# A change to a kernel

A Trainium2 kernel in raw Bass. Each change is traced through the code before it is run; then its result is given, and at the end why.

## The kernel

This version passes the check below. Parts that the changes do not touch are left out, as marked.

~~~python
from contextlib import ExitStack
import concourse.bass as bass
from concourse import mybir
import numpy as np
ALU = mybir.AluOpType
ACT = mybir.ActivationFunctionType
AX = mybir.AxisListType
F32 = mybir.dt.float32
F16 = mybir.dt.float16
I32 = mybir.dt.int32
P = 128
NIMG, H, W, C = 8, 32, 32, 192
CA, CB = 128, 64
NTOK = NIMG * H * W
T = NTOK // P
TI = T // NIMG
# ... lines 17 to 26 left out
HID0 = sum(W0_WIDTHS)
# ... lines 28 to 32 left out
HEADS, DH = 12, 16
# ... lines 34 to 37 left out
class Count:
    def __init__(self, eng, sem):
        self.eng, self.sem, self.n = eng, sem, 0
# ... lines 41 to 45 left out
    def link(self, ins):
        self.mark(ins)
        self.wait()
# ... lines 49 to 53 left out
class Kit:
    def __init__(self, nc, ctx, tag):
        self.nc, self.ctx, self.tag = nc, ctx, tag
    def sb(self, name, shape, dt=F32):
        return self.ctx.enter_context(self.nc.sbuf_tensor(f"{self.tag}_{name}", shape, dt))
    def ps(self, name, shape=(P, 512), dt=F32):
        return self.ctx.enter_context(self.nc.psum_tensor(f"{self.tag}_{name}", list(shape), dt))
    def sem(self, name):
        sem = self.nc.alloc_semaphore(f"{self.tag}_{name}")
        USED.append(sem)
        return sem
def bc(ap, n):
    return ap.unsqueeze(2).to_broadcast([ap.shape[0], ap.shape[1], n])
# ... lines 67 to 81 left out
    ch.link(dve.scalar_tensor_tensor(out=var, in0=tmp, scalar=0.25, in1=var,
                                     op0=ALU.mult, op1=ALU.add))
def stage_offsets(nc, io, X, xn, st, ident, om, bias, grid, table):
    with ExitStack() as ctx:
# ... lines 86 to 112 left out
        def _(sp):
            def load(g, u):
                sp.dma_start(X[:, at(g * TI, TI), :], io["x"][at(g * TI * P, TI * P)]
                             .rearrange("(t p) c -> p t c", p=P)).then_inc(s_img[u], 16)
# ... lines 117 to 122 left out
            load(0, 0)
            load(1, 1)
# ... lines 125 to 135 left out
            load(2, 0)
            with sp.Fori(0, NIMG // 2 - 2) as i:
                for u in range(2):
                    sp.wait_ge(s_img[1 - u], 16 * (i + 1 + u))
                    load(2 * i + u + 3, 1 - u)
                    store(2 * i + u, u)
            sp.wait_ge(s_img[1], 16 * (NIMG // 2 - 1))
            load(NIMG - 1, 1)
            for g in range(NIMG - 4, NIMG):
                store(g, g % 2)
            for tab in s_tab:
                sp.wait_ge(tab, 1 + 4 * 16 * (NIMG // 2))
# ... lines 148 to 155 left out
        def _(dve):
# ... lines 157 to 214 left out
            with dve.Fori(0, NIMG // 2 - 1) as i:
# ... lines 216 to 219 left out
            image(NIMG - 1, 1, NIMG // 2 - 1, following=False)
            gather_conv(NIMG - 2, 0)
            gather_conv(NIMG - 1, 1)
        @block.scalar
        def _(act):
# ... lines 225 to 250 left out
            with act.Fori(0, NIMG // 2 - 1) as i:
# ... lines 252 to 255 left out
            image(NIMG - 1, 1, following=False)
            conv_low(NIMG - 2, 0)
            conv_low(NIMG - 1, 1)
        @block.tensor
        def _(pe):
# ... lines 261 to 272 left out
            def conv(g, u):
# ... lines 274 to 276 left out
                for j in range(TI):
                    o = j * 2 * NOM
                    for tap in range(K9):
                        ky, kx = tap // 3, tap % 3
                        first = j == 0 and tap == 0
                        for n, (pad, wt, cols) in enumerate(((pad_hi, w_a, 2), (pad_b, w_b, 2), (pad_lo, w_a, 1))):
# ... lines 283 to 288 left out
            with pe.Fori(0, NIMG // 2 - 1) as i:
# ... lines 290 to 293 left out
            image(NIMG - 1, 1)
            conv(NIMG - 2, 0)
            conv(NIMG - 1, 1)
class Corners:
# ... lines 298 to 301 left out
    def __init__(self, k, om, bias, grid, scratch, wts, idx):
        self.nc, self.om, self.bias, self.grid, self.wts, self.idx = k.nc, om, bias, grid, wts, idx
        N = T * K9
        self.flat = {n: scratch[:, i * N:(i + 1) * N] for i, n in enumerate(self.NAMES)}
        self.fl = scratch[:, len(self.NAMES) * N:].bitcast(I32)
        self.s_ch, self.s_z = k.sem("corners_chain"), k.sem("mask_logits")
        self.s_m, self.s_ready = k.sem("mask_ready"), k.sem("corners_ready")
# ... lines 309 to 313 left out
    def rows_and_weights(self, dve, ch, part):
# ... lines 315 to 340 left out
        ch.link(v.scalar_tensor_tensor(out=t, in0=f["by"], scalar=float(W), in1=f["bx"], op0=ALU.mult, op1=ALU.add))
# ... lines 342 to 347 left out
        for n, (y, x) in enumerate((("y0", "x0"), ("y0", "x1"), ("y1", "x0"), ("y1", "x1"))):
            last = v.tensor_tensor(self.wts[:, t0:t1, :, n], tk(f[y]), tk(f[x]), ALU.mult)
        ch.link(last)
def stage_deform(nc, io, om, bias, grid, scratch, table, Y, ones, ident, sums):
    with ExitStack() as ctx:
# ... lines 353 to 374 left out
        blocks = [list(range(4 * q, min(4 * q + 4, CONV_M))) for q in range(BANKS)]
# ... lines 376 to 475 left out
        def _(pe):
# ... lines 477 to 482 left out
            def turn(t, u, banks):
                for q in banks:
# ... lines 485 to 487 left out
                    for j, m in enumerate(blocks[q]):
# ... lines 489 to 531 left out
def stage_batchnorm(nc, io, X, Y, sums, st):
    with ExitStack() as ctx:
        k = Kit(nc, ctx, "bn")
        par = k.sb("par", [P, 3, C])
        mean, var, scale, shift = (k.sb(n, [P, 1, C]) for n in ("mean", "var", "scale", "shift"))
        s_in, s_ch, s_var, s_sd = k.sem("loaded"), k.sem("dve_chain"), k.sem("variance_ready"), k.sem("std_ready")
        s_mul, s_z, s_gelu, s_add = k.sem("scaled"), k.sem("normalised"), k.sem("gelu_done"), k.sem("added")
        s_aff = k.sem("scale_shift_ready")
        block = ctx.enter_context(nc.Block())
        GRP = 8
        @block.sync
        def _(sp):
            for n, name in enumerate(("gamma", "beta", "conv_b")):
                sp.dma_start(par[:, n, :], io[name].to_broadcast([P, C])).then_inc(s_in, 16)
        @block.vector
        def _(dve):
            v, ch = nc.vector, Count(dve, s_ch)
            m, q, sc, sh = mean[:, 0], var[:, 0], scale[:, 0], shift[:, 0]
            dve.wait_ge(s_in, 48)
            ch.link(v.tensor_scalar(m, sums[:, 0:C], 1.0 / NTOK, None, ALU.mult))
            ch.link(v.tensor_scalar(q, sums[:, C:2 * C], 1.0 / NTOK, None, ALU.mult))
            ch.link(v.tensor_tensor(sc, m, m, ALU.mult))
            ch.link(v.tensor_tensor(q, q, sc, ALU.subtract))
            ch.link(v.tensor_scalar(q, q, 0.0, 1e-5, ALU.max, ALU.add))
            dve.sem_inc(s_var, 1)
            ch.link(v.tensor_tensor(sh, m, par[:, 2], ALU.add))
            ch.link(v.tensor_tensor(sh, par[:, 2], sh, ALU.subtract))
            dve.wait_ge(s_sd, 1)
            ch.link(v.reciprocal(q, q))
            ch.link(v.tensor_tensor(sc, q, par[:, 0], ALU.mult))
            ch.link(v.tensor_tensor(sh, sh, sc, ALU.mult))
            ch.link(v.tensor_tensor(sh, sh, par[:, 1], ALU.add))
            dve.sem_inc(s_aff, 1)
            def scaled(g):
                y = Y[:, at(g * GRP, GRP), :]
                v.tensor_tensor(y, y, scale[:].to_broadcast([P, GRP, C]), ALU.mult).then_inc(s_mul, 1)
            def add_back(g):
                dve.wait_ge(s_gelu, g + 1)
                x = X[:, at(g * GRP, GRP), :]
                v.tensor_tensor(x, x, Y[:, at(g * GRP, GRP), :], ALU.add).then_inc(s_add, 1)
            def stats(g):
                dve.wait_ge(s_add, g + 1)
                for j in range(GRP):
                    v.bn_stats(st[:, at(g * GRP + j), :], X[:, at(g * GRP + j), :])
            G = T // GRP
            scaled(0)
            scaled(1)
            with dve.Fori(2, G) as g:
                scaled(g)
                add_back(g - 2)
                stats(g - 2)
            for g in (G - 2, G - 1):
                add_back(g)
                stats(g)
        @block.gpsimd
        def _(pool):
            pool.wait_ge(s_aff, 1)
            with pool.Fori(0, T // GRP) as g:
                pool.wait_ge(s_mul, g + 1)
                y = Y[:, at(g * GRP, GRP), :]
                nc.gpsimd.tensor_tensor(y, y, shift[:].to_broadcast([P, GRP, C]), ALU.add).then_inc(s_z, 1)
        @block.scalar
        def _(act):
            act.wait_ge(s_var, 1)
            nc.scalar.activation(var[:, 0], var[:, 0], ACT.Sqrt).then_inc(s_sd, 1)
            with act.Fori(0, T // GRP) as g:
                act.wait_ge(s_z, g + 1)
                y = Y[:, at(g * GRP, GRP), :]
                nc.scalar.activation(y, y, ACT.Gelu).then_inc(s_gelu, 1)
PIECE = 768
def split_parts(srcs, hi, lo):
    for c in range(0, hi.shape[1], PIECE):
        d = min(c + PIECE, hi.shape[1])
        yield [(src[:, c:d], p0) for src, p0 in srcs], hi[:, c:d], lo[:, c:d]
def split_up(src, wa_h, wa_l, wbb, wbl):
    yield from split_parts([(src[0:CA], 0)], wa_h, wa_l)
    yield from split_parts([(src[CA:C], 0), (src[CA:C], CB)], wbb, wbl[0:CB])
def split_down(src, hi, lo):
    step = PIECE // C
    for n in range(0, src.shape[0] // P, step):
        m = min(n + step, src.shape[0] // P)
# ... lines 613 to 621 stand in the diff
    def load(self, sp, begin=0, end=None):
        for n, (srcs, hi, lo) in list(enumerate(self.parts))[begin:end]:
            if n >= self.NB:
                sp.wait_ge(self.s_done, n - self.NB + 1)
            for src, p0 in srcs:
                rows = src.shape[0]
                dst = self.buf[p0:p0 + rows, n % self.NB, 0:hi.shape[1]]
# ... lines 629 to 639 stand in the diff
            pool.wait_ge(self.s_hi, n + 1)
            rows = lo.shape[0]
            v.tensor_tensor(lo, self.buf[0:rows, r, 0:w], hi[0:rows], ALU.subtract).then_inc(self.s_done, 1)
def stage_route(nc, io, tag, X, st, xh, xl, xb, comb_t, ident, eps, router, nexp, topk, parts, halves, shared_bias=None):
    with ExitStack() as ctx:
        k = Kit(nc, ctx, tag)
        RING = 4
        NR = router.shape[1]
        mean, rstd, tmp = k.sb("mean", [P, T]), k.sb("rstd", [P, T]), k.sb("tmp", [P, T])
        xd = k.sb("xd", [P, RING, C])
        RSCALE = 64.0
        rf = k.sb("rf", [P, 2, NR])
        rs = k.sb("rs", [P, 2, 2, NR], F16)
        prob = k.sb("prob", [P, T, LG])
        rest = k.sb("rest", [P, T, LG])
        top = k.sb("top", [P, T, 8])
        red = k.sb("red", [P, T])
        sgb = k.sb("sgb", [P, 1])
        comb = rest
        combt = k.sb("combt", [LG, NTOK])
        NC = nexp + (shared_bias is not None)
        weights = Splitter(k, parts)
        ps_t = [k.ps(f"t{i}") for i in range(RING)]
        ps_l = k.ps("logits", [P, T * 2 * LG])
        s_w, s_ch = k.sem("router_loaded"), k.sem("dve_chain")
        s_var, s_sd, s_xd = k.sem("variance_ready"), k.sem("std_ready"), k.sem("tile_normalised")
        s_tp, s_hi, s_lo, s_log = k.sem("transposed"), k.sem("hi_ready"), k.sem("lo_ready"), k.sem("logits_ready")
        s_comb, s_ct, s_cc, s_st = k.sem("comb_ready"), k.sem("comb_turned"), k.sem("comb_copied"), k.sem("comb_stored")
        s_rs, s_part = k.sem("router_split"), k.sem("lo_logits_copied")
        s_sub, s_exp, s_sgb = k.sem("logits_shifted"), k.sem("exp_done"), k.sem("bias_loaded")
        s_half = k.sem("halves_cleared")
        block = ctx.enter_context(nc.Block())
        @block.sync
        def _(sp):
            sp.dma_start(rf[:, 0], router[0:CA]).then_inc(s_w, 16)
            sp.dma_start(rf[0:CB, 1], router[CA:C]).then_inc(s_w, 16)
            sp.dma_start(rf[CB:P, 1], router[CA:C]).then_inc(s_w, 16)
            if shared_bias is not None:
                sp.dma_start(sgb[:], shared_bias.to_broadcast([P, 1])).then_inc(s_sgb, 16)
            weights.load(sp)
            sp.wait_ge(s_cc, 1 + T // RING)
            sp.dma_start(comb_t[0:NC], combt[0:NC, :]).then_inc(s_st, 16)
            sp.wait_ge(s_st, 16)
        @block.gpsimd
        def _(pool):
            for half in halves:
                nc.gpsimd.memset(half, 0.0).then_inc(s_half, 1)
            pool.wait_ge(s_half, len(halves))
            weights.split(pool)
        @block.vector
        def _(dve):
            v, ch = nc.vector, Count(dve, s_ch)
            finish_stats(v, ch, st, mean[:], rstd[:], tmp[:], eps)
            dve.sem_inc(s_var, 1)
            dve.wait_ge(s_sd, 1)
            ch.link(v.reciprocal(rstd[:], rstd[:]))
            dve.wait_ge(s_w, 48)
            ch.link(v.tensor_scalar(rf[:], rf[:], RSCALE, None, ALU.mult))
            ch.link(v.tensor_copy(rs[:, :, 0], rf[:]))
            ch.link(v.tensor_tensor(rs[:, :, 1], rf[:], rs[:, :, 0], ALU.subtract))
            dve.sem_inc(s_rs, 1)
            def normalise(t, r):
                m, s = mean[:, at(t)], rstd[:, at(t)]
                v.tensor_scalar(xd[:, r, :], X[:, at(t), :], m, s, ALU.subtract, ALU.mult).then_inc(s_xd, 1)
            def low(t, r):
                dve.wait_ge(s_hi, t + 1)
                cols = at(t * P, P)
                v.tensor_tensor(xl[:, cols], ps_t[r][:, 0:P], xh[:, cols], ALU.subtract)
                v.tensor_tensor(xb[CB:P, cols], ps_t[r][CB:P, P:2 * P], xb[CB:P, cols], ALU.subtract).then_inc(s_lo, 1)
            SKEW = 3
            for t in range(RING):
                normalise(t, t)
                if t >= SKEW:
                    low(t - SKEW, t - SKEW)
            with dve.Fori(1, T // RING) as q:
                for r in range(RING):
                    normalise(RING * q + r, r)
                    low(RING * q + r - SKEW, (r - SKEW) % RING)
            for t in range(T - SKEW, T):
                low(t, t % RING)
# ... lines 720 to 723 left out
            ch.link(v.tensor_reduce(red[:], prob[:, :, 0:nexp], AX.X, ALU.max))
            ch.link(v.tensor_tensor(prob[:, :, 0:nexp], prob[:, :, 0:nexp], bc(red[:], nexp), ALU.subtract))
# ... lines 726 to 747 left out
            ch.link(v.tensor_reduce(red[:], comb[:, :, 0:nexp], AX.X, ALU.add))
            ch.link(v.reciprocal(red[:], red[:]))
            if shared_bias is not None:
# ... lines 751 to 754 left out
                ch.link(v.tensor_tensor(red[:], red[:], tmp[:], ALU.mult))
            ch.link(v.tensor_tensor(comb[:, :, 0:nexp], comb[:, :, 0:nexp], bc(red[:], nexp), ALU.mult))
# ... lines 757 to 809 left out
def stage_ffn(nc, tag, X, xh, xl, xb, comb_t, up, gate, down, loads, func, st=None, out=None):
    with ExitStack() as ctx:
        k = Kit(nc, ctx, tag)
        NH, NL = down[0].shape[1], len(loads)
# ... lines 814 to 833 left out
        load_of = {blk: n for n, (_, blks) in enumerate(loads) for blk in blks}
        group_dmas = [sum(len(rows) for rows, _ in loads[q * CG:(q + 1) * CG]) for q in range(len(s_coef))]
        last_block = [loads[min((q + 1) * CG, NL) - 1][1][-1] for q in range(len(s_coef))]
        @block.sync
        def _(sp):
            sp.sem_inc(s_hf, HB)
            def load(i, q):
                tok = i % NCHUNK * CHUNK
                for n in range(q * CG, min((q + 1) * CG, NL)):
                    for e, r0, r1 in loads[n][0]:
                        sp.dma_start(coef[r0:r1, n, :], comb_t[e:e + 1, at(tok, CHUNK)].to_broadcast([r1 - r0, CHUNK]))\
                          .then_inc(s_coef[q], 16)
            for q in range(len(s_coef)):
                load(0, q)
            with sp.Fori(0, NCHUNK) as i:
                for q in range(len(s_coef)):
                    sp.wait_ge(s_hf, HB + i * NH + last_block[q] + 1)
                    load(i + 1, q)
# ... lines 852 to 859 left out
        def _(pe):
# ... lines 861 to 880 left out
            def expert(i, n):
                pe.wait_ge(s_hl, 1 + i * NH + n + 1)
                s = n % HB
                for j in range(TC):
# ... lines 885 to 887 left out
                    for m, (a, b) in enumerate(((hh, down[0]), (hh, down[1]), (hl, down[0]))):
# ... lines 889 to 964 left out
class Plan:
    def __init__(self, k):
        self.mean, self.rstd, self.nbias = (k.sb(n, [P, T]) for n in ("mean", "rstd", "nbias"))
        self.alpha = k.sb("alpha", [P, T])
        self.gate = k.sb("gates", [P, 2, T])
        self.slot, self.result = (k.sb(n, [P, 2, T], I32) for n in ("slots", "results"))
        self.ends = k.sb("region_ends", [P, E1], I32)
        self.expert, self.rows = (k.sb(n, [P, SLOT_CHUNKS], I32) for n in ("chunk_expert", "chunk_rows"))
NSH = HID1S // P
# ... lines 974 to 979 left out
class Hidden:
    def __init__(self, phase, chunk, par, n, k, res, buf=0):
        self.phase, self.chunk, self.par, self.n, self.k, self.res = phase, chunk, par, n, k, res % HRING
        self.buf = buf % XBUF
        self.routed = phase == 1
        self.narrow = self.routed and n == 1
# ... lines 986 to 1018 left out
def stage_moe(nc, io, X, st, xh, xl, xb, plan, gu, down_r, down_s, xrow, xs, ys, out):
    with ExitStack() as ctx:
# ... lines 1021 to 1047 left out
        before, count = k.sb("before", [P, E1, E1]), k.sb("count", [P, SLOT_CHUNKS, 1])
# ... lines 1049 to 1082 left out
        def rows_in(b):
            return b.phase == 0 and b.chunk + AHEAD_ROWS < NIMG
        def routes_in(b):
            return b.phase == 0 and b.chunk + AHEAD_ROUTE < NIMG
        @block.sync
        def _(sp):
# ... lines 1089 to 1103 left out
            for g in range(NIMG):
# ... lines 1105 to 1111 left out
                for a, dst in enumerate((xh, xb, xl)):
# ... lines 1113 to 1136 left out
            for i, sem in enumerate(s_sc):
# ... lines 1138 to 1189 left out
        def _(pe):
# ... lines 1191 to 1199 left out
            def logits(g, par, begin=False):
                pe.wait_ge(s_xt[g % 2], 48 * (g // 2 + 1))
                for j in range(TI):
                    o, cols = side_logits[par][:, j * NR:(j + 1) * NR], at((g * TI + j) * P, P)
                    terms = [(x, rs[:, b, s]) for x, b in ((xh, 0), (xl, 0), (xb, 1)) for s in range(2)]
                    for m, (x, r) in enumerate(terms):
                        last = nc.tensor.matmul(o, x[:, cols], r, start=(begin and j == 0 and m == 0),
                                                stop=(m == len(terms) - 1), skip_group_check=True)
                last.then_inc(s_log, 1)
            def ranks(g, par, begin=False):
                pe.wait_ge(s_mask, g + 1)
                nc.tensor.matmul(side_rank[par][:, 0:TI * E1], lower[:], mask[:].rearrange("p t e -> p (t e)"),
                                 start=begin, stop=False, skip_group_check=True)
# ... lines 1213 to 1238 left out
            def down(b):
# ... lines 1240 to 1250 left out
                for j in range(TC):
# ... lines 1252 to 1258 left out
                    end = b.n == (1 if b.routed else NSH - 1)
                    for m, (h, w) in enumerate(terms):
                        last = nc.tensor.matmul(o, h[:, b.res, tok], w, start=(b.n == 0 and j % 2 == 0 and m == 0),
                                                stop=(end and m == len(terms) - 1), skip_group_check=True)
# ... lines 1263 to 1345 left out
        def _(dve):
# ... lines 1347 to 1368 left out
            def first_max(x, m, out):
                pc.link(v.tensor_reduce(m, x, AX.X, ALU.max))
                pc.link(v.tensor_tensor(seen[:], x, bc(m, E1), ALU.is_equal))
                pc.link(v.tensor_tensor(seen[:], seen[:], order[:].to_broadcast([P, TI, E1]), ALU.mult))
                pc.link(v.tensor_reduce(rank_of[:], seen[:], AX.X, ALU.max))
                pc.link(v.tensor_tensor(out, seen[:], bc(rank_of[:], E1), ALU.is_equal))
# ... lines 1375 to 1401 left out
            def list_chunks():
                dve.wait_ge(s_slot, NIMG)
# ... lines 1404 to 1432 left out
                each = [P, T, E1]
                for ab in range(2):
                    lc.link(v.tensor_scalar(rank1[:, :, 0], plan.slot[:, ab], 1.0, None, ALU.add))
                    lc.link(v.tensor_tensor(moved, base0[:].to_broadcast(each), rank1[:].to_broadcast(each), ALU.is_le))
                    lc.link(v.tensor_tensor(moved, moved, move[:].to_broadcast(each), ALU.mult))
# ... lines 1438 to 1465 left out
                t = (b.chunk - PHASE_A) * TI + j
                x = X[:, at(t), :].rearrange("p o c -> p (o c)")
                dve.wait_ge(s_got[j], 32 * (b.chunk - PHASE_A + 1))
                v.scalar_tensor_tensor(out=x, in0=got[:, j, 0, :], scalar=plan.gate[:, 0, at(t)], in1=x,
                                       op0=ALU.mult, op1=ALU.add).then_inc(s_ca, 1)
                dve.wait_ge(s_ca, t + 1)
                v.scalar_tensor_tensor(out=x, in0=got[:, j, 1, :], scalar=plan.gate[:, 1, at(t)], in1=x,
                                       op0=ALU.mult, op1=ALU.add).then_inc(s_cb, 1)
            def step(b):
                ahead = b.later(2)
                if ahead is not None:
                    mult(ahead)
                ahead = b.later(1)
                if ahead is not None:
                    low(ahead)
                if rows_in(b) and b.n - 1 in ROWS_AT:
                    row_low(b.chunk + AHEAD_ROWS, ROWS_AT[b.n - 1])
                if b.phase == 0 and b.chunk == PHASE_A - 1 and b.n == 0:
                    list_chunks()
                if routes_in(b):
                    if b.n == 2:
                        choose(b.chunk + AHEAD_ROUTE, 1 - b.par)
                    if b.n == 4:
                        place(b.chunk + AHEAD_ROUTE, 1 - b.par)
                if b.phase == 2:
                    if b.n == 0:
                        dve.wait_ge(s_acc, 2 + b.chunk)
                    for j in TILES_AT[b.n]:
                        add_routed(b, j)
                if not b.routed and b.n == NSH - 1:
                    add_shared(b)
            for g in range(AHEAD_ROWS):
                for js in ROWS_AT.values():
                    row_low(g, js)
            choose(0, 0)
            first_two = [Hidden(0, 0, 0, n, n, n) for n in range(2)]
            for b in first_two:
                mult(b)
            low(first_two[0])
            place(0, 0)
            walk_hidden(dve, step)
            dve.wait_ge(s_hl, K_LAST + PHASE_A * NSH)
            dve.wait_ge(s_acc, 2 + NCHUNK)
def stage_attention(nc, io, X, st, ident, spare, parts, halves, xrow):
    with ExitStack() as ctx:
        k = Kit(nc, ctx, "att")
        RING, HALF = 4, CHUNK
        N = H * W
        HT = TI * HEADS
        mean, rstd, tmp, nbias = (k.sb(n, [P, T]) for n in ("mean", "rstd", "tmp", "nbias"))
        row = spare[:, 2 * N:2 * N + TI * ROW // 2].bitcast(F16).rearrange("p (t c) -> p t c", c=ROW)
        x16 = k.sb("x", [P, 2, 3, N], F16)
        QSCALE = 64.0
        wqh, wql = k.sb("wq_hi", [P, 2, C], F16), k.sb("wq_lo", [P, 2, C], F16)
        xd = k.sb("xd", [P, TI, C])
        val = spare[:, 0:2 * N].rearrange("p (b n) -> p b n", b=2)
        w, w2 = (spare[:, i * 4 * N:(i + 1) * 4 * N].rearrange("p (u b n) -> p u b n", u=2, b=2) for i in (1, 2))
        scr = k.sb("scr", [P, 2, HALF])
        pib = k.sb("pi_channels", [P, 2, 2, HALF])
        wq, wo, wos = k.sb("wq", [P, 2, C]), k.sb("wo", [P, 2, C]), k.sb("wos", [P, 2, C])
        hm, rm = k.sb("headmask", [P, 2, HEADS]), k.sb("rm", [P, 2, HEADS])
        temp = k.sb("temp", [P, 1, HEADS])
        ssq = k.sb("ssq", [P, 2, 2, 2])
        rn = k.sb("rn", [P, 2])
        z, pi = k.sb("z", [P, TI, HEADS]), k.sb("pi", [P, TI, HEADS])
        red = k.sb("red", [P, TI])
        pe_ = k.sb("pi_spread", [P, TI, C])
        dot, psum_pi, att = k.sb("dot", [P, 2, 2]), k.sb("sum_pi", [P, 2, 2]), k.sb("attn", [P, 2, 2])
        ps_t = [k.ps("ta"), k.ps("tb")]
        ps_q = [[k.ps(f"q{h}{b}") for b in "ab"] for h in range(2)]
        ps_s, ps_o = k.ps("s"), k.ps("o")
        out_pair = (ps_o[:, 0:2 * C], ps_s[:, P:P + 2 * C])
        ROWSB = (P, CB)
        c0 = (0, CA)
        s_in, s_ch0, s_ch = k.sem("loaded"), k.sem("setup_chain"), k.sem("dve_chain")
        s_var, s_sd, s_xd = k.sem("variance_ready"), k.sem("std_ready"), k.sem("tile_normalised")
        s_rhi, s_row = k.sem("row_hi"), k.sem("row_ready")
        s_rst, s_xt = [k.sem(f"rows_stored{i}") for i in range(2)], [k.sem(f"rows_turned{i}") for i in range(2)]
        s_nb, s_wq = k.sem("bias_ready"), k.sem("wq_split")
        s_q, s_w = k.sem("qkv_half"), k.sem("w_half_kept")
# ... lines 1546 to 1552 stand in the diff
        def _(pool):
# ... lines 1554 to 1560 stand in the diff
        AHEAD = 2
        @block.sync
        def _(sp):
            for name, dst in (("qkv", wq), ("out_w", wo), ("headmask", hm)):
                for b in range(2):
                    sp.dma_start(dst[0:ROWSB[b], b, :], io[name][c0[b]:c0[b] + ROWSB[b]]).then_inc(s_in, 16)
            sp.dma_start(temp[:, 0, :], io["temp"].to_broadcast([P, HEADS])).then_inc(s_in, 16)
            sp.dma_start(wos[CB:CB + 1, 1, :], io["out_b"]).then_inc(s_in, 16)
            sp.dma_start(wq[CB:P, 1, :], io["qkv"][CA:C]).then_inc(s_in, 16)
            def turned(g):
                for h in range(2):
                    sp.wait_ge(s_row, g * TI + (h + 1) * RING)
                    tok = slice(g * N + h * HALF, g * N + (h + 1) * HALF)
                    sp.dma_start(xrow[tok].rearrange("(t p) c -> p t c", p=P),
                                 row[:, h * RING:(h + 1) * RING, :]).then_inc(s_rst[h], 16)
                for h in range(2):
                    sp.wait_ge(s_rst[h], 16 * (g + 1))
                if g > 1:
                    sp.wait_ge(s_q, 1 + 2 * (g - 2) + 2)
# ... lines 1580 to 1589 stand in the diff
            finish_stats(v, c, st, mean[:], rstd[:], tmp[:], 1e-6)
            dve.sem_inc(s_var, 1)
            dve.wait_ge(s_sd, 1)
            c.link(v.reciprocal(rstd[:], rstd[:]))
            c.link(v.scalar_tensor_tensor(out=nbias[:], in0=mean[:], scalar=-1.0, in1=rstd[:], op0=ALU.mult, op1=ALU.mult))
            dve.sem_inc(s_nb, 1)
            def row_low(g, h):
                t = g * TI + (h + 1) * RING
                dve.wait_ge(s_rhi, t)
                y, x = row[:, h * RING:(h + 1) * RING], xd[:, h * RING:(h + 1) * RING]
                v.tensor_tensor(y[:, :, C:C + CB], x[:, :, CA:C], y[:, :, CA:C], ALU.subtract)
                v.tensor_tensor(y[:, :, C + CB:ROW], x[:, :, 0:CA], y[:, :, 0:CA], ALU.subtract).then_inc(s_row, RING)
            def head(g, u, ch):
                dve.wait_ge(s_w, 1 + 2 * g + 2)
                dve.wait_ge(s_s, 1 + g)
                ch.link(v.tensor_tensor(rn[:], ssq[:, u, :, 0], ssq[:, u, :, 1], ALU.add))
                ch.link(v.tensor_scalar(rn[:], rn[:], 1e-24, None, ALU.max))
                ch.link(v.reciprocal(rn[:], rn[:]))
                ch.link(v.tensor_tensor(rm[:], hm[:], bc(rn[:], HEADS), ALU.mult))
                dve.sem_inc(s_r, 1)
            def softmax(g, ch):
                dve.wait_ge(s_s, 1 + g + 1)
                lg = ps_s[:, 0:HT].rearrange("p (t h) -> p t h", h=HEADS)
                ch.link(v.tensor_tensor(z[:], lg, temp[:].to_broadcast([P, TI, HEADS]), ALU.mult))
                ch.link(v.tensor_reduce(red[:], z[:], AX.X, ALU.max))
                ch.link(v.tensor_tensor(z[:], z[:], bc(red[:], HEADS), ALU.subtract))
                dve.sem_inc(s_sub, 1)
# ... lines 1617 to 1626 stand in the diff
                    dve.wait_ge(s_sum, 1 + 2 * g + h + 1)
                    cols = slice(h * HALF, (h + 1) * HALF)
                    for b in range(2):
                        r = slice(0, ROWSB[b])
                        v.tensor_tensor(val[r, b, cols], w[r, u, b, cols], pib[r, h, b], ALU.mult)
                        last = v.scalar_tensor_tensor(out=scr[r, b], in0=w2[r, u, b, cols], scalar=1.0, in1=pib[r, h, b],
                                                      op0=ALU.mult, op1=ALU.mult, accum_out=dot[r, b, h:h + 1])
                    last.then_inc(s_vh, 1)
                    dve.wait_ge(s_vh, 2 * g + h + 1)
                a, s = att[:, :, 0], att[:, :, 1]
                ch.link(v.tensor_tensor(a, dot[:, :, 0], dot[:, :, 1], ALU.add))
                ch.link(v.scalar_tensor_tensor(out=s, in0=psum_pi[:, :, 0], scalar=1e-8, in1=psum_pi[:, :, 1],
                                               op0=ALU.add, op1=ALU.add))
                ch.link(v.reciprocal(s, s))
                ch.link(v.tensor_tensor(a, a, s, ALU.mult))
                ch.link(v.tensor_scalar(a, a, 1.0, None, ALU.add))
                ch.link(v.reciprocal(a, a))
                for b in range(2):
                    r = slice(0, ROWSB[b])
                    last = v.tensor_scalar(wos[r, b], wo[r, b], att[r, b, 0:1], -1.0, ALU.mult, ALU.mult)
                ch.link(last)
                dve.sem_inc(s_fold, 1)
            def add(g):
                for r in range(TI // 2):
                    dve.wait_ge(s_o, 1 + 4 * g + r + 1)
                    x = X[:, at(g * TI + 2 * r, 2), :]
                    v.tensor_tensor(x, out_pair[r % 2].rearrange("p (t c) -> p t c", c=C), x, ALU.add).then_inc(s_add, 1)
            for h in range(2):
                row_low(0, h)
            dve.wait_ge(s_in, 144)
            c.link(v.tensor_scalar(wq[:], wq[:], QSCALE, None, ALU.mult))
            c.link(v.tensor_copy(wqh[:], wq[:]))
            c.link(v.tensor_tensor(wql[:], wq[:], wqh[:], ALU.subtract))
            c.link(v.memset(wql[CB:P, 1], 0.0))
            dve.sem_inc(s_wq, 1)
            for h in range(2):
                row_low(1, h)
            for t_ in (dot[:], psum_pi[:], ssq[:], hm[CB:P, 1]):
                last = v.memset(t_, 0.0)
            c.link(v.memset(val[CB:CB + 1, 1], 1.0))
            dve.sem_inc(s_sum, 1)
            def stats(g):
                dve.wait_ge(s_add, 2 + 4 * g + 4)
                for j in range(TI):
                    t = g * TI + j
                    v.bn_stats(st[:, at(t), :], X[:, at(t), :])
            def step(g, u, now=False, before=False, last=False):
                if before:
                    head(g - 1, 1 - u, ch)
                if g >= 3:
                    stats(g - 3)
                if last:
                    values(g - 2, u, ch)
                if g + AHEAD < NIMG:
                    row_low(g + AHEAD, 0)
                if before:
                    softmax(g - 1, ch)
                if g + AHEAD < NIMG:
                    row_low(g + AHEAD, 1)
                if last:
                    add(g - 2)
            ch = Count(dve, s_ch)
            images(step)
            stats(NIMG - 1)
        @block.scalar
        def _(act):
            act.wait_ge(s_var, 1)
            nc.scalar.activation(rstd[:], rstd[:], ACT.Sqrt).then_inc(s_sd, 1)
            act.wait_ge(s_nb, 1)
            def rows(g, h):
                js = range(h * RING, (h + 1) * RING)
                if g > 0:
                    act.wait_ge(s_row, (g - 1) * TI + (h + 1) * RING)
                for j in js:
                    t = g * TI + j
                    nc.scalar.activation(xd[:, j], X[:, t, :], ACT.Identity, bias=nbias[:, t:t + 1],
                                         scale=rstd[:, t:t + 1]).then_inc(s_xd, 1)
                act.wait_ge(s_xd, g * TI + (h + 1) * RING)
                if g > 0:
                    act.wait_ge(s_rst[h], 16 * g)
# ... lines 1707 to 1722 left out
            def sum_pi(g, h):
                act.wait_ge(s_p, 1 + 2 * g + h + 1)
# ... lines 1725 to 1731 left out
            def step(g, u, now=False, before=False, last=False):
                if last:
                    sum_pi(g - 2, 0)
                if g + AHEAD < NIMG:
# ... lines 1736 to 1740 left out
                if g + AHEAD < NIMG:
# ... lines 1742 to 1750 left out
        def _(pe):
            pe.sem_inc(s_fold, 2)
            for one in (s_q, s_w, s_sub, s_s, s_p, s_o, s_add, s_add):
# ... lines 1754 to 1772 left out
            def head_sums(g, u):
# ... lines 1774 to 1777 left out
                for j in range(TI):
                    o = ps_s[:, j * HEADS:(j + 1) * HEADS]
# ... lines 1780 to 1783 left out
            def turn_pi(g, h):
                pe.wait_ge(s_pe, g + 1)
                pe.wait_ge(s_sum, 1 + 2 * g + h)
                for j in range(RING):
                    for b in range(2):
                        last = nc.tensor.transpose(ps_t[b][0:ROWSB[b], j * P:(j + 1) * P],
                                                   pe_[:, h * RING + j, c0[b]:c0[b] + ROWSB[b]], ident[:])
                last.then_inc(s_p, 1)
            def out_project(g):
                pe.wait_ge(s_fold, 2 + g + 1)
                for r in range(TI // 2):
                    pe.wait_ge(s_add, 4 * g + r + 1)
                    if r == 1 and not (isinstance(g, int) and g == NIMG - 1):
# ... lines 1797 to 1815 left out
def program(nc, io, out):
    table = nc.dram_tensor("corner_table", (NTOK + FRONT, 4 * C), F32, kind="Internal").ap()
    USED.clear()
    with ExitStack() as ctx:
# ... lines 1820 to 1840 left out
        with ExitStack() as ffn:
# ... lines 1842 to 1844 left out
            parts = list(split_up(io["w1_0"], *up)) + list(split_down(io["w2_0"], *down))
            stage_route(nc, io, "route0", X, st, xh, xl, xb, comb_t, ident, 1e-5, io["router0"], E0, 8, parts,
                        [up[3][CB:P, :]])
            loads, blk = [], 0
            for e, w in enumerate(W0_WIDTHS):
                loads.append(([(e, 0, P)], [blk + j for j in range(w // P)]))
                blk += w // P
            stage_ffn(nc, "ffn0", X, xh, xl, xb, comb_t, up, None, down, loads, ACT.Gelu_apprx_tanh, st)
        clear_semaphores(nc)
        with ExitStack() as ffn:
# ... lines 1855 to 1859 left out
            parts = list(split_up(io["w_gu"], *gu[0:3], gu[3])) + list(split_up(io["w_down_r"], *down_r))
            parts += list(split_down(io["wsd"], *down_s))
            xrow = nc.dram_tensor("token_rows", (NTOK, ROW), F16, kind="Internal").ap()
            stage_attention(nc, io, X, st, ident, Y[:].rearrange("p t c -> p (t c)"), parts,
# ... lines 1864 to 1881 left out
def layouts(i):
# ... lines 1883 to 1892 left out
    return {
        "x": f(ar["x"].reshape(NIMG, C, H * W).transpose(0, 2, 1).reshape(NTOK, C)),
# ... lines 1895 to 1905 left out
        "temp": f(ar["L1_conv_temp"].reshape(1, HEADS)),
        "out_w": f(ar["L1_conv_out_w"].T),
        "out_b": f(ar["L1_conv_out_b"].reshape(1, C)),
        "headmask": f((np.arange(C)[:, None] // DH == np.arange(HEADS)).astype(np.float32)),
# ... lines 1910 to 1919 left out
def kernel(**inputs):
# ... lines 1921 to 1924 left out
    io = {n[3:]: nc.dram_tensor(n, a.shape, mybir.dt.from_np(a.dtype), kind="ExternalInput").ap()
# ... lines 1926 to 1929 left out
    return np.ascontiguousarray(got.reshape(NIMG, H * W, C).transpose(0, 2, 1)).reshape(NIMG, C, H, W)
~~~

## The check

Each version is built for the chip and then run in the instruction-level simulator with its race detector on. The run must end, and the outputs must be finite and agree with the reference within bounds. A version can fail by a data race, a semaphore race, a deadlock, NaN or inf, wrong values, a read of memory that it has not written, or a refusal by the build. The simulator fills memory that was never written with NaN and refuses most reads of bytes that still belong to an earlier tile.

## Change 1, to the kernel above

~~~diff
--- before.py
+++ after.py
@@ -613,9 +613,8 @@
         yield ([(src[n * P:m * P].rearrange("(n p) c -> p n c", p=P), 0)],
                hi[:, n:m].rearrange("p n c -> p (n c)"), lo[:, n:m].rearrange("p n c -> p (n c)"))
 class Splitter:
-    NB = 2
-    def __init__(self, k, parts):
-        self.nc, self.parts = k.nc, parts
+    def __init__(self, k, parts, buffers=2):
+        self.nc, self.parts, self.NB = k.nc, parts, buffers
         self.buf = k.sb("piece", [P, self.NB, PIECE])
         self.s_in = [k.sem(f"piece_loaded{i}") for i in range(self.NB)]
         self.s_hi, self.s_done = k.sem("piece_hi"), k.sem("piece_split")
@@ -629,11 +628,11 @@
                 if len(src.shape) == 3:
                     dst = dst.rearrange("p (n c) -> p n c", c=C)
                 sp.dma_start(dst, src).then_inc(self.s_in[n % self.NB], 16)
-    def split(self, pool):
-        v, loads = self.nc.gpsimd, [0] * self.NB
-        for n, (srcs, hi, lo) in enumerate(self.parts):
+    def split(self, pool, begin=0, end=None):
+        v = self.nc.gpsimd
+        for n, (srcs, hi, lo) in list(enumerate(self.parts))[begin:end]:
             r = n % self.NB
-            loads[r] += len(srcs)
+            loads = [sum(len(p[0]) for p in self.parts[i:n + 1:self.NB]) for i in range(self.NB)]
             pool.wait_ge(self.s_in[r], 16 * loads[r])
             w = hi.shape[1]
             v.tensor_copy(hi, self.buf[0:hi.shape[0], r, 0:w]).then_inc(self.s_hi, 1)
@@ -1546,7 +1545,9 @@
         s_r, s_s, s_sub, s_exp = k.sem("norms_ready"), k.sem("head_sums"), k.sem("logits_shifted"), k.sem("exp_done")
         s_pe, s_p, s_vh, s_sum = k.sem("pi_spread"), k.sem("pi_turned"), k.sem("values_half"), k.sem("pi_summed")
         s_fold, s_o, s_add = k.sem("weights_scaled"), k.sem("out_pair"), k.sem("pair_added")
-        weights = Splitter(k, parts)
+        s_pi = k.sem("pi_ready")
+        EACH = -(-len(parts) // (NIMG - 1))
+        weights = Splitter(k, parts, EACH)
         s_half = k.sem("halves_cleared")
         block = ctx.enter_context(nc.Block())
         @block.gpsimd
@@ -1554,7 +1555,13 @@
             for half in halves:
                 nc.gpsimd.memset(half, 0.0).then_inc(s_half, 1)
             pool.wait_ge(s_half, len(halves))
-            weights.split(pool)
+            weights.split(pool, 0, EACH)
+            for g in range(NIMG):
+                pool.wait_ge(s_pi, g + 1)
+                pool.wait_ge(s_p, 1 + 2 * g)
+                nc.gpsimd.tensor_copy(pe_[:].rearrange("p t (h d) -> p (t h) d", d=DH),
+                                      bc(pi[:].rearrange("p t h -> p (t h)"), DH)).then_inc(s_pe, 1)
+                weights.split(pool, (g + 1) * EACH, (g + 2) * EACH)
         def images(step):
             for g in range(NIMG + 2):
                 step(g, g % 2, now=g < NIMG, before=1 <= g <= NIMG, last=g >= 2)
@@ -1580,10 +1587,10 @@
                 for a in range(3):
                     sp.dma_start_transpose(x16[:, g % 2, a].unsqueeze(1),
                                            xrow[g * N:(g + 1) * N, a * P:(a + 1) * P]).then_inc(s_xt[g % 2], 16)
-            each = -(-len(parts) // (NIMG - 1))
             for g in range(NIMG):
                 turned(g)
-                weights.load(sp, g * each, (g + 1) * each)
+                if g != 1:
+                    weights.load(sp, max(g - 1, 0) * EACH, max(g, 1) * EACH)
         @block.vector
         def _(dve):
             v, c = nc.vector, Count(dve, s_ch0)
@@ -1617,10 +1624,8 @@
                 dve.wait_ge(s_exp, g + 1)
                 ch.link(v.tensor_reduce(red[:], z[:], AX.X, ALU.add))
                 ch.link(v.reciprocal(red[:], red[:]))
-                ch.link(v.tensor_tensor(pi[:], z[:], bc(red[:], HEADS), ALU.mult))
-                dve.wait_ge(s_p, 1 + 2 * g)
-                v.tensor_copy(pe_[:].rearrange("p t (h d) -> p (t h) d", d=DH),
-                              bc(pi[:].rearrange("p t h -> p (t h)"), DH)).then_inc(s_pe, 1)
+                dve.wait_ge(s_pe, g)
+                v.tensor_tensor(pi[:], z[:], bc(red[:], HEADS), ALU.mult).then_inc(s_pi, 1)
             def values(g, u, ch):
                 dve.wait_ge(s_o, 1 + 4 * g)
                 for h in range(2):
~~~

### Trace

1. The hunks, in order.
   - `Splitter.__init__`: `NB` becomes a per-object value, default 2. It sizes `buf` and the list `s_in`.
   - `split`: takes `begin, end`, and `loads` is recomputed from `self.parts` for each part.
   - Attention names: new semaphore `s_pi`, `EACH = ceil(len(parts)/7)`, and a `Splitter` with `EACH` slots.
   - Pool block: splits the first `EACH` parts, then for each image waits `s_pi` and `s_p`, copies `pi` to `pe_` (incrementing `s_pe`) and splits the next `EACH` parts.
   - Sync block: the load groups shift. g=0 loads group 0, g=1 loads none, g=2..7 load groups 1..6.
   - Vector `softmax`: the copy to `pe_` and the `s_p` wait go. The write of `pi` becomes unlinked with `.then_inc(s_pi, 1)`, after `dve.wait_ge(s_pe, g)`.

2. Default use in `stage_route`: `Splitter(k, parts)` gives NB=2, and `weights.split(pool)` runs the whole list. Is the new `loads` equal to the old running sum? At n=0, r=0 it is `parts[0:1:2]`, one part. At n=3, r=1 it is `parts[1:4:2]`, parts 1 and 3. `p[0]` is `srcs`, so `len(p[0])` counts its DMAs, two for the `wbb` pieces. `load` issues one increment of 16 per `src`. The threshold is identical to before.

3. Are all pieces loaded and split in the attention stage? Write E for `EACH`. Loads are `max(g - 1, 0) * EACH` to `max(g, 1) * EACH`: g=0 gives [0,E), g=2 gives [E,2E), g=5 gives [4E,5E), g=7 gives [6E,7E). Since E is the ceiling of len/7, 7E covers the list. Pool splits [0,E) first, then at g=0 [E,2E), at g=5 [6E,7E). At g=6 and g=7 the slices start at 7E and 8E, so they are empty. Every part is met once on each side, in ascending n.

4. Slot reuse. Part n uses slot `n % E`. For n >= E, `load` waits `s_done >= n - E + 1`, which means part n-E has finished its low part. That instruction reads `buf` last, and the `hi` copy precedes it through `pool.wait_ge(self.s_hi, n + 1)`. So no DMA overwrites a slot still being read. Could two parts' DMAs share one `s_in[r]` in flight, the hazard the Trainium skill's DMA page warns of? The same `s_done` wait keeps only one part per slot in flight, and the threshold for a part counts all its DMAs at 16 each. Within a two-source part both DMAs are required in full. Closed.

5. Could the Sync queue and Pool wait on each other? Pool after copy 0 splits [E,2E), loaded by Sync at g=2 behind `turned(2)`. `turned(2)` needs `s_row` of image 2, from `row_low(2, 0)` and `row_low(2, 1)` in vector `step(0)`, and `s_q >= 3`, which image 0 provides. The load of [E,2E) needs `s_done` up to E, which the initial split gives from the group loaded at g=0. Nothing there needs copy 1.

6. A middle trip, Sync g=5. `turned(5)` needs `row_low(5, 1)`, which vector `step(3)` issues after `softmax(2)`. `softmax(2)` waits `s_pe >= 2`, so copies 0 and 1. Copy 1 follows the split of group 1 on Pool, loaded at Sync g=2. The load at g=5 is group 4, [4E,5E). It waits for group 3, split after copy 2, which needs `s_pi >= 3` from `softmax(2)`, already issued, and group 3's load at g=4. Each dependence points to an earlier trip.

7. The tail. Pool at g=5 splits group 6, loaded at Sync g=7 behind `turned(7)`. That needs `row_low(7, 1)` in `step(5)`, after `softmax(4)`, which needs `s_pe >= 4`, so copy 3. It also needs `s_q >= 1 + 2 * 5 + 2 = 13`, the projections of image 5. Copy 6 waits behind that split, but nothing required for `turned(7)` belongs to image 6's softmax. Copy 7 needs `s_pi >= 8` from `softmax(7)`, issued in `step(8)` with `before` true. The part of PE's and Activation's step order that is left out cannot be traced, but its printed waits are on the same `s_pe`, `s_p` and `s_sum` counts as before. No cycle shows.

8. `pi` between vector and Pool. `softmax(g)` writes `pi` and increments `s_pi`; Pool waits `s_pi >= g + 1` before reading, so the read sees completed data. Overwriting `pi` for g+1 first requires `s_pe >= g + 1`, the increment at completion of copy g. At g=0 the wait is for 0 and nothing has read `pi`. Both directions are ordered.

9. `pe_` between Pool and PE. `turn_pi(g, h)` waits `s_pe >= g + 1`, then increments `s_p` once per half. With the preloaded 1, after image g-1 `s_p` is 1 + 2g, exactly the Pool wait before overwriting. For g=0 the preloaded 1 meets it; for g=3 the value 7 needs all six halves. `s_p` is incremented only in PE's stream as printed. This is ordered too.

10. Did the removed vector wait on `s_p`, or the loss of `link`, protect something else? The unlinked `pi` instruction still reads `z` and `red`. The next `softmax` overwrites both before reaching its `s_pe` wait. Is that write ordered? In `step(g)` with `g >= 2`, `values(g - 2)` comes before `softmax(g - 1)`. It waits `s_sum >= 1 + 2 * (g - 2) + h + 1`. The matching `sum_pi` waits `s_p`, which follows `turn_pi`, which follows copy g-2, which waited `s_pi`. So the `pi` instruction of image g-2 has completed before `z` or `red` changes. The first case is `softmax(1)` in `step(2)`, preceded by `values(0)`. It closes through this chain.

11. The operands on Pool: `pi`, `pe_` and `buf` come from `k.sb`, so SBUF and fp32. The destination is viewed as [128, 96, 16] and the source broadcast to the same shape. No PSUM operand appears. Each Q7 core reads and writes its own partitions; the Trainium skill's warning about Pool instructions concerns partitions written by a different core, and `pi` has a semaphore wait anyway. The later split instructions touch other buffers.

12. Does the larger `buf` fit? Each slot is 768 * 4 = 3072 bytes per partition. It grows only if E exceeds 2, which needs more than 14 parts. The weight widths are left out, so neither E nor the total can be formed. A similar limit holds for semaphores: `s_pi` adds one and `piece_loaded` adds E - 2. Nothing printed shows an overflow.

13. Start-up values: `EACH` is defined before the Pool and Sync closures use it, and `self.NB` is set before `buf` and `s_in` are made. `s_pi` is made with `k.sem`, so it joins `USED`.

14. Weighing. The riskiest new access is the unlinked write of `pi` read by Pool, with `z` and `red` reused after it. It is closed by `.then_inc(s_pi, 1)`, by `dve.wait_ge(s_pe, g)`, and by the `s_sum` chain in `values`. The shifted loads match the splits and form no cycle. Residual risk lies in space or semaphore count, whose sizes are not printed, and in the omitted PE order. The forecast is a pass.

Verdict before the run: it passes the check (chance of passing: 84 in 100).

### Result

The version passed the check.

## Why change 1 passed

A near version deadlocked:

~~~text
DeadlockException: Deadlock detected!
simulate(): machine quiescent with 10 timeline(s) still parked — deadlock:
  Core 0: PL waits for DVE, DVE waits for ACT, ACT waits for SP, SP waits for PL.
  The program has branches, so an instruction said to be still to come may never run.
  Core 0: PL is stuck at I-7354 (EventSemaphore, just before kernel.py:1563): att_pi_ready (Sem127) is 0 and must be >= 1. DVE I-7652 (TensorTensor, kernel.py:1628) would add 1, but comes 9 instructions after I-7636, where DVE is stuck; 7 more instructions would add to it.
[cut]
~~~

From that version to this one:

~~~diff
--- before.py
+++ after.py
@@ -614,7 +614,6 @@
                hi[:, n:m].rearrange("p n c -> p (n c)"), lo[:, n:m].rearrange("p n c -> p (n c)"))
 class Splitter:
-    NB = 2
-    def __init__(self, k, parts):
-        self.nc, self.parts = k.nc, parts
+    def __init__(self, k, parts, buffers=2):
+        self.nc, self.parts, self.NB = k.nc, parts, buffers
         self.buf = k.sb("piece", [P, self.NB, PIECE])
         self.s_in = [k.sem(f"piece_loaded{i}") for i in range(self.NB)]
@@ -1548,6 +1547,6 @@
         s_fold, s_o, s_add = k.sem("weights_scaled"), k.sem("out_pair"), k.sem("pair_added")
         s_pi = k.sem("pi_ready")
-        weights = Splitter(k, parts)
         EACH = -(-len(parts) // (NIMG - 1))
+        weights = Splitter(k, parts, EACH)
         s_half = k.sem("halves_cleared")
         block = ctx.enter_context(nc.Block())
@@ -1591,5 +1590,6 @@
             for g in range(NIMG):
                 turned(g)
-                weights.load(sp, g * EACH, (g + 1) * EACH)
+                if g != 1:
+                    weights.load(sp, max(g - 1, 0) * EACH, max(g, 1) * EACH)
         @block.vector
         def _(dve):
~~~

The weak place is the ring around Sync, Pool, Vector and Activation.

In the near version, with two slots and `weights.load(sp, g * EACH, (g + 1) * EACH)`, Sync at g=1 loads group 1. When `EACH` exceeds 2, part EACH+2 waits for `s_done` EACH+1. Pool splits part EACH only after `pool.wait_ge(s_pi, g + 1)`. That increment comes from `softmax(0)` in vector `step(1)`, behind `row_low(3, 0)`. Its `s_rhi` wait needs Activation's `rows(3, 0)`, which waits for `s_rst[0]` at 48, and `turned(2)` supplies the last 16. Sync has not reached it. The message gives this ring, "PL waits for DVE, DVE waits for ACT, ACT waits for SP, SP waits for PL", with `att_pi_ready` at 0. It does not name Sync's exact part, so that is likely.

Now `if g != 1` lets `turned(2)` run first. `Splitter(k, parts, EACH)` makes group 1 wait only for `s_done` up to EACH, which the initial split supplies.

For g >= 3 the load waits for group g-2, split after copy g-3. `turned(g)` has already waited for `row_low(g, 1)`, which follows `softmax(g-3)`. The rule is in the code: a producer must not wait on a consumer that needs the producer's later work. Either edit alone is not run.

On a chip. No chip run of this version is shown, and a pass in the simulator leaves that open.

The trace in hindsight. The forecast was right. Steps 5 to 7 decided it: recounted, group 1 needs only the initial split, and later loads wait on copies whose softmax is already issued. They leave out two edges of the ring, Vector's `dve.wait_ge(s_rhi, t)` and Activation's `act.wait_ge(s_rst[h], 16 * g)`, through which the near version stopped; the g=2 and g=5 conclusions hold with them, since `turned(g-1)` precedes each such load. Step 12's size rested on left-out weight widths; the near deadlock implies `EACH` above 2, and the pass settles that the buffer and semaphores were accepted. Step 7's Activation and PE order rested on left-out lines; the pass settles that no deadlock occurred.

To carry over. When a consumer loop is interleaved with image work, check whether the loading queue can block on a slot freed only after work that needs that same queue's later transfers. Follow the ring through every engine, including waits on stored-row buffers, and count slots against the group size.
